# A change to a kernel

A Trainium2 kernel in raw Bass. Each change is traced through the code before it is run; then its result is given, and at the end why.

## The inputs

From the reference program:

~~~python
kernel_name = 'mk_adj_ffn_d4_adj_r2_86b6fa'
~~~

The reference program's inputs, by name, type and shape:

~~~text
x: float32 [1354, 256]
adj: float32 [1354, 1354]
L0_gnn_W: float32 [256, 256]
L0_gnn_b: float32 [256]
L0_ffn_Wg: float32 [256, 8]
L0_ffn_W1: float32 [8, 256, 512]
L0_ffn_b1: float32 [8, 512]
L0_ffn_W2: float32 [8, 512, 256]
L0_ffn_b2: float32 [8, 256]
L1_ffn_gate_w: float32 [8, 256]
L1_ffn_gate_b: float32 [8]
L1_ffn_sw1: float32 [2, 1024, 256]
L1_ffn_sb1: float32 [2, 1024]
L1_ffn_sw2: float32 [2, 256, 1024]
L1_ffn_sb2: float32 [2, 256]
L1_ffn_rw1: float32 [8, 1024, 256]
L1_ffn_rb1: float32 [8, 1024]
L1_ffn_rw2: float32 [8, 256, 1024]
L1_ffn_rb2: float32 [8, 256]
L2_gnn_W_node: float32 [256, 256]
L2_gnn_b_node: float32 [256]
L2_gnn_K: float32 [4, 256, 256]
L2_gnn_A_self: float32 [4, 256]
L2_gnn_A_neigh: float32 [4, 256]
L2_ffn_in_proj_w: float32 [1024, 256]
L2_ffn_conv_w: float32 [512, 1, 4]
L2_ffn_conv_b: float32 [512]
L2_ffn_x_proj_w: float32 [48, 512]
L2_ffn_dt_proj_w: float32 [512, 16]
L2_ffn_dt_proj_b: float32 [512]
L2_ffn_A_log: float32 [512, 16]
L2_ffn_D_skip: float32 [512]
L2_ffn_out_proj_w: float32 [256, 512]
L2_ffn_moe_w1: float32 [2, 512, 256]
L2_ffn_moe_b1: float32 [2, 512]
L2_ffn_moe_w2: float32 [2, 256, 512]
L2_ffn_moe_b2: float32 [2, 256]
L3_gnn_W_sa: float32 [256, 256]
L3_gnn_a_sa: float32 [1, 512]
L3_gnn_W_gcnb: float32 [256, 256]
L3_gnn_b_gcnb: float32 [256]
L3_gnn_Wa: float32 [1, 512]
L3_gnn_ba: float32 [1]
L3_gnn_Wb: float32 [1, 512]
L3_gnn_bb: float32 [1]
L3_ffn_Wr: float32 [256, 8]
L3_ffn_W1: float32 [8, 256, 1024]
L3_ffn_b1: float32 [8, 1024]
L3_ffn_W2: float32 [8, 1024, 256]
L3_ffn_b2: float32 [8, 256]
~~~

## The kernel

This version passes the check below. Parts that the changes do not touch are left out, as marked.

~~~python
from contextlib import ExitStack
import concourse.bass as bass
from concourse import mybir
F32 = mybir.dt.float32
F16 = mybir.dt.float16
ALU = mybir.AluOpType
ACT = mybir.ActivationFunctionType
AX_X = mybir.AxisListType.X
P = 128
N = 1354
D = 256
KD = D // P
NT = -(-N // P)
LAST = N - (NT - 1) * P
CW = 512
NC = -(-N // CW)
TPC = CW // P
XC = D + 4
DI = 512
DB = DI // P
DS = 16
DR = 16
TAPS = 4
MW = 452
MN = NC * MW
EPS = 1e-5
NEG = -10000000000.0
H_BANKS, Y_BANKS = 4, 2
CHUNK_W = [min(CW, N - c * CW) for c in range(NC)]
CHUNK_T = [range(c * TPC, min((c + 1) * TPC, NT)) for c in range(NC)]
def rows(t):
    return P if t < NT - 1 else LAST
FFN = {"f0": (8, 4), "f1": (10, 8), "f2": (2, 4), "f3": (8, 8)}
T_ITEMS = KD * NC
STAGES = [
# ... lines 36 to 56 left out
Y_END = _y
LOADS0 = {"f0": 0, "f1": 8, "f2": 18, "f3": 20}
XS, WS, HS = 256.0, 256.0, 64.0
PIECE = 1024
PIECES = {k: 2 * fb * KD * P // PIECE for k, (_, fb) in FFN.items()}
PIECE0, ITEM0 = {}, {}
_p = _i = 0
for _name, (_e, _fb) in FFN.items():
    PIECE0[_name], ITEM0[_name] = _p, _i
    _p, _i = _p + _e * PIECES[_name], _i + _e * NC * _fb
X_SPLIT0 = {"f0": 0, "f1": 1, "f2": 2, "f3": 3}
LN = {n: i for i, n in enumerate(["g0", "f0", "g1", "f1", "g2", "m_a", "m_b", "f2", "g3", "f3"])}
GROUPS = [range(0, 2 * TPC), range(2 * TPC, NT)]
GROUP_C = [range(0, 2), range(2, NC)]
J_GROUPS = [(0, 6), (6, NT)]
def ln_count(ln, g):
    if ln in ("m_a", "m_b"):
        return 2 * LN["m_a"] + 2 * g + (1 if ln == "m_a" else 2)
    return 2 * LN[ln] + g + 1
GATE = {"f0": 0, "f1": 1, "f3": 2}
DMA = 16
def build(nc, a, out):
    ctx = ExitStack()
    with ctx:
        def sb(name, shape):
            return ctx.enter_context(nc.sbuf_tensor(name, shape, F32))
        def sb16(name, shape):
            return ctx.enter_context(nc.sbuf_tensor(name, shape, F16))
        def sem(name):
            return ctx.enter_context(nc.semaphore(name))
# ... lines 87 to 90 left out
        wparts = sb16("wparts", [P, 2, 2, 2, 8 * D])
# ... lines 92 to 94 left out
        work = sb("work", [P, 2 * NT * CW])
        V = sb("V", [P, NT * XC])
# ... lines 97 to 100 left out
        before = sb("before", [P, 64])
# ... lines 102 to 110 left out
        mds = sb("mds", [P, DB])
        malog = sb("malog", [P, DB * DS])
        mA = sb("mA", [P, DB * DS])
        carry = sb("carry", [P, DB * DS])
# ... lines 115 to 155 left out
        xs = adjT[:, 0:DB * MN].rearrange("p (d n) -> p d n", d=DB)
        o = DB * MN
        delta, u, zg = [adjT[:, o + i * DB * MW:o + (i + 1) * DB * MW].rearrange("p (d n) -> p d n", d=DB)
                        for i in range(3)]
        o += 3 * DB * MW
        mwin = adjT[:, o:o + KD * 1024].rearrange("p (k n) -> p k n", k=KD)
        mwx = adjT[:, o + 2048:o + 2048 + DB * 48].rearrange("p (k n) -> p k n", k=DB)
        mwdt = adjT[0:DR, o + 2240:o + 2240 + DI]
        mwo = adjT[:, o + 2752:o + 2752 + DB * D].rearrange("p (k n) -> p k n", k=DB)
        xcp = [work[:, i * 1360:i * 1360 + TAPS - 1 + MN] for i in range(2)]
        cacc = [work[:, (2 + i) * 1360:(2 + i) * 1360 + MN] for i in range(2)]
        q = DB * MW
        dA = [work[:, i * q:(i + 1) * q].rearrange("p (d n) -> p d n", d=DB) for i in range(2)]
        hC = [work[:, (2 + i) * q:(3 + i) * q].rearrange("p (d n) -> p d n", d=DB) for i in range(2)]
        dBx = work[:, 4 * q:5 * q].rearrange("p (d n) -> p d n", d=DB)
        hS = work[:, 5 * q:6 * q].rearrange("p (d n) -> p d n", d=DB)
        dbc = row[0:48, 0:MN]
        xh = V[:, 0:NT * D].rearrange("p (j n) -> p j n", j=NT)
        XB = xT[:, 0:NT * D].rearrange("p (j n) -> p j n", j=NT)
        psH = [ctx.enter_context(nc.psum_tensor(f"psH{i}", [P, 512], F32)) for i in range(H_BANKS)]
        psY = [ctx.enter_context(nc.psum_tensor(f"psY{i}", [P, 512], F32)) for i in range(Y_BANKS)]
        psM = [ctx.enter_context(nc.psum_tensor(f"psM{i}", [P, 512], F32)) for i in range(2)]
        psB, psC = psY, psM
        x_in = sem("x_in")
        adj_in = [sem(f"adj_in{j}") for j in range(NT)]
# ... lines 181 to 190 left out
        w_hi = sem("w_hi")
        w_split = sem("w_split")
# ... lines 193 to 223 left out
        fin_ready = sem("fin_ready")
        fin_sig = sem("fin_sig")
        act_chain = sem("act_chain")
        pad_zero = sem("pad_zero")
        conv_done = sem("conv_done")
        xs_ready = sem("xs_ready")
        sp_ready = sem("sp_ready")
        m_dA = sem("m_dA")
        m_bc = sem("m_bc")
        m_hc = sem("m_hc")
        m_acc = sem("m_acc")
        m_dbc = sem("m_dbc")
        m_chain = sem("m_chain")
        m_y = sem("m_y")
        out_done = sem("out_done")
        block = ctx.enter_context(nc.Block())
        @block.sync
        def _(sp):
            sp.dma_start(x[:, :, :], a["x"]).then_inc(x_in, DMA)
            sp.dma_start(ident[:, :], a["ident"]).then_inc(ident_in, DMA)
            sp.dma_start(g0w, a["g0w"]).then_inc(g0_in, DMA)
            for j in range(NT):
                sp.dma_start(adj3[:, j, :], a["adj"][:, j, :]).then_inc(adj_in[j], DMA)
            def load_expert(stage_, e, slot, q):
                k, n = stage_[1], PIECES[stage_]
                fb = FFN[stage_][1]
                sp.dma_start(b1[:, slot, 0:fb], a[f"b1_{k}"][bass.ds(e, 1)].rearrange("a p f -> (a p) f")).then_inc(b_in[slot], DMA)
                sp.dma_start(b2[:, slot, :], a[f"b2_{k}"][bass.ds(e, 1)].broadcast_to([P, D])).then_inc(b_in[slot], DMA)
                for i in range(n):
                    w = a[f"w{1 + i // (n // 2)}_{k}"][bass.ds(e, 1)].rearrange("a p f -> (a p) f")
                    o_ = i % (n // 2) * PIECE
                    sp.wait_ge(w_split, q + (i + 1))
                    sp.dma_start(stage[:, i % 2, :], w[:, o_:o_ + PIECE]).then_inc(st_in[i % 2], DMA)
            def load_first(stage_, before_stage):
                for s in range(2):
                    if before_stage:
                        n = FFN[before_stage][0]
                        sp.wait_ge(y_used, Y_BANKS + Y0[before_stage] + NT * (n - 1 + s))
                    load_expert(stage_, s, s, PIECE0[stage_] + s * PIECES[stage_])
            def load_rest(stage_):
                n = FFN[stage_][0]
                with sp.Fori(1, n // 2) as pair:
                    for s in range(2):
                        sp.wait_ge(y_used, pair * 2 * NT + (Y_BANKS + Y0[stage_] + NT * (s - 1)))
                        load_expert(stage_, pair * 2 + s, s, pair * (2 * PIECES[stage_]) + (PIECE0[stage_] + s * PIECES[stage_]))
            load_first("f0", None)
            load_rest("f0")
            load_first("f1", "f0")
            load_rest("f1")
            load_first("f2", "f1")
            load_first("f3", "f2")
            load_rest("f3")
            sp.wait_ge(y_used, Y_BANKS + Y_END)
            sp.dma_start(out[0:(NT - 1) * P, :].rearrange("(t p) d -> p t d", p=P), x[:, 0:NT - 1, :]).then_inc(out_done, DMA)
            sp.dma_start(out[(NT - 1) * P:N, :], x[0:LAST, NT - 1, :]).then_inc(out_done, DMA)
            sp.wait_ge(out_done, 2 * DMA)
        @block.gpsimd
        def _(pool):
            n_const = 0
            for dst, key in ((before[:, :], "before"), (wgate[:, :, :, :], "wgate"),
                             (bnode[:, :], "bnode"), (mcw[:, :, :], "mcw"), (mcb[:, :], "mcb"), (mdb[:, :], "mdb"),
                             (mds[:, :], "mds"), (malog[:, :], "malog")):
                pool.dma_start(dst, a[key]).then_inc(const_in, DMA)
                n_const += 1
            for dst, key, w in ((bias0[:, :], "bias0", D), (bias3[:, :], "bias3", D), (bgate[:, :], "bgate", 8), (bab[:, :], "bab", 2)):
                pool.dma_start(dst, a[key].broadcast_to([P, w])).then_inc(const_in, DMA)
                n_const += 1
            assert n_const == N_CONST
            pool.wait_ge(part_done, 1)
            pool.wait_ge(y_used, Y_BANKS + Y0["f0"])
            pool.partition_all_reduce(nB, cnt, P, bass.bass_isa.ReduceOp.add).then_inc(all_done, 1)
            pool.partition_all_reduce(row[:, 0:N], mxp, P, bass.bass_isa.ReduceOp.max).then_inc(all_done, 1)
            pool.dma_start(g2n, a["g2n"]).then_inc(gw_in, DMA)
            pool.wait_ge(y_used, Y_BANKS + Y0["g2"])
            pool.dma_start(g2k, a["g2k"]).then_inc(gk_in, DMA)
            pool.wait_ge(blk_exp, 2 * NC)
            for dst, key in ((mwin, "mwin"), (mwx, "mwx"), (mwdt, "mwdt"), (mwo, "mwo")):
                pool.dma_start(dst, a[key]).then_inc(mw_in, DMA)
            pool.wait_ge(y_used, Y_BANKS + Y0["f2"])
            pool.dma_start(adjT[:, :], a["adj"].rearrange("p j n -> p (j n)")).then_inc(adj_again, DMA)
            pool.wait_ge(y_used, Y_BANKS + Y0["g3"])
            for dst, key in ((g3t, "g3t"), (g3a, "g3a"), (g3l[:, :, 0:D + 2], "g3l"), (g3r[:, :, 0:D], "g3sa"),
                             (g3r[:, :, D + 2:D + 4], "g3x")):
                pool.dma_start(dst, a[key]).then_inc(gw_in, DMA)
            pool.wait_ge(adj_again, DMA)
        @block.tensor
        def _(pe):
            pe.sem_inc(y_done, 1)
            pe.wait_ge(ident_in, DMA)
            def transposes(src, stage, ln):
                i = H0[stage]
                for g, chunks in enumerate(GROUP_C):
                    pe.wait_ge(ln_out, ln_count(ln, g))
                    for c in chunks:
                        for k in range(KD):
                            pe.wait_ge(h_used, i + 1)
                            for n, t in enumerate(CHUNK_T[c]):
                                last = nc.tensor.transpose(psH[i % H_BANKS][:, n * P:(n + 1) * P],
                                                           src[:, t, k * P:(k + 1) * P], ident[:, :])
                            last.then_inc(h_done, 1)
                            i += 1
                pe.wait_ge(h_used, H_BANKS + i)
            def gate_logits(stage):
                g = GATE[stage]
                for t in range(NT):
                    for k in range(KD):
                        last = nc.tensor.matmul(psM[0][:, t * 8:(t + 1) * 8], xT3[:, k, t * P:(t + 1) * P],
                                                wgate[:, g, k, :], start=(k == 0), stop=(k == KD - 1))
                last.then_inc(g_done, 1)
            def ffn(stage):
# ... lines 334 to 338 left out
                def body(pair):
                    def hidden(s, c):
                        for f in range(fb):
                            i = (s * NC + c) * fb + f
                            pe.wait_ge(h_used, pair * per_h + (h0 + i + 1))
                            for k in range(KD):
                                for wq, xq in parts:
                                    last = nc.tensor.matmul(psH[(h0 + i) % H_BANKS][:, 0:CHUNK_W[c]],
                                                            wparts[:, s, 0, wq, (k * fb + f) * P:(k * fb + f + 1) * P],
                                                            x16[xq][:, k, c * CW:c * CW + CHUNK_W[c]],
                                                            start=(k == wq == xq == 0), stop=(k == KD - 1 and wq == 1))
                            last.then_inc(h_done, 1)
                    def output(s, c):
                        pe.wait_ge(h_split, pair * (per_h // 2) + (2 + (i0 + (s * NC + c + 1) * fb) // 2))
                        for n, t in enumerate(CHUNK_T[c]):
                            i = s * NT + t
                            pe.wait_ge(y_used, pair * per_y + (y0 + i + 1))
                            for f in range(fb):
                                for hq, wq in parts:
                                    last = nc.tensor.matmul(psY[(y0 + i) % Y_BANKS][0:rows(t), 0:D],
                                                            hT[fb][(s * NC + c) % 2][hq][:, f, n * P:n * P + rows(t)],
                                                            wparts[:, s, 1, wq, f * D:(f + 1) * D],
                                                            start=(f == hq == wq == 0), stop=(f == fb - 1 and hq == 1))
                            last.then_inc(y_done, 1)
                    order = [(s, c) for s in range(2) for c in range(NC)]
                    for n, (s, c) in enumerate(order):
                        if c == 0:
                            pe.wait_ge(w_split, pair * per_w + (2 + PIECE0[stage] + s * PIECES[stage] + PIECES[stage] // 2))
                        hidden(s, c)
                        if c == 0:
                            pe.wait_ge(w_split, pair * per_w + (2 + PIECE0[stage] + (s + 1) * PIECES[stage]))
                        if n:
                            output(*order[n - 1])
# ... lines 372 to 375 left out
                body(experts // 2 - 1)
            def attend(y, tiles, src, off, values, cols, built=None, before=0):
                for t in tiles:
                    pe.wait_ge(y_used, y + 1)
                    for j in range(NT):
                        if built is not None and t == tiles[0] and j in (J_GROUPS[0][0], J_GROUPS[1][0]):
                            pe.wait_ge(built, before + 1 + (j > 0))
                        last = nc.tensor.matmul(psY[y % Y_BANKS][0:rows(t), 0:cols],
                                                src[0:rows(j), j, t * P - off:t * P - off + rows(t)],
                                                values[0:rows(j), j, 0:cols], start=(j == 0), stop=(j == NT - 1))
                    last.then_inc(y_done, 1)
                    y += 1
                return y
            def project(y, src3, w3, blocks, cols):
                for t in range(NT):
                    pe.wait_ge(y_used, y + 1)
                    for k in range(blocks):
                        last = nc.tensor.matmul(psY[y % Y_BANKS][0:rows(t), 0:cols], src3[:, k, t * P:t * P + rows(t)],
                                                w3[:, k, 0:cols], start=(k == 0), stop=(k == blocks - 1))
                    last.then_inc(y_done, 1)
                    y += 1
                return y
# ... lines 398 to 457 left out
            with pe.Fori(0, NC) as c:
                i = H0["mamba_scan"]
                for d in range(DB):
                    pe.wait_ge(h_used, c * (2 * DB) + (i + 1))
                    if d == 0:
                        pe.wait_ge(m_y, c + 1)
                        pe.wait_ge(m_dbc, c + 1)
                    nc.tensor.matmul(psH[i % H_BANKS][:, 0:MW], mwdt[:, d * P:(d + 1) * P], dbcc[0:DR, :],
                                     start=True, stop=True).then_inc(h_done, 1)
                    i += 1
                for d in range(DB):
                    pe.wait_ge(h_used, c * (2 * DB) + (i + 1))
                    for k in range(KD):
                        last = nc.tensor.matmul(psH[i % H_BANKS][:, 0:MW], mwin[:, k, DI + d * P:DI + (d + 1) * P],
                                                xT3[:, k, bass.ds(c * MW, MW)], start=(k == 0), stop=(k == KD - 1))
                    last.then_inc(h_done, 1)
                    i += 1
                pe.wait_ge(h_used, c * (2 * DB) + (H_BANKS + i))
                def spread(n):
                    pe.wait_ge(m_hc, c * DS + (n + 1))
                    nc.tensor.matmul(psB[n % 2][:, 0:MW], ident[0:48, DR + n:DR + n + 1].broadcast_to([48, P]),
                                     dbcc[:, :], start=True, stop=True)
                    nc.tensor.matmul(psC[n % 2][:, 0:MW], ident[0:48, DR + DS + n:DR + DS + n + 1].broadcast_to([48, P]),
                                     dbcc[:, :], start=True, stop=True).then_inc(m_bc, 1)
                spread(0)
                spread(1)
                for n in range(DS):
                    pe.wait_ge(m_hc, c * DS + (n + 3))
                    for d in range(DB):
                        last = nc.tensor.matmul(psH[(H0["mamba_scan"] + d) % H_BANKS][:, 0:MW], ident[:, :], hC[n % 2][:, d, :],
                                                start=(n == 0), stop=(n == DS - 1))
                    last.then_inc(m_acc, 1)
                    if n + 2 < DS:
                        spread(n + 2)
            pe.wait_ge(m_y, NC + 1)
            project(Y0["mamba_out"], xs, mwo, DB, D)
            transposes(xh, "t_f2", "f2")
            ffn("f2")
            transposes(xn, "g3", "g3")
            pe.wait_ge(gw_in, 6 * DMA)
            for k2 in range(KD):
                for k in range(KD):
                    last = nc.tensor.matmul(psM[0][:, 2 * k2:2 * k2 + 2], g3t[:, k, k2 * P:(k2 + 1) * P], g3a[:, k, :],
# ... lines 501 to 515 left out
            y = attend(y, range(NT), adj3, 0, V3, D + 2)
            for c in range(NC):
                y = attend(y, CHUNK_T[c], block3[c % 2], c * CW, xn, D + 1, blk, 2 * (NC + c))
            transposes(V3, "t_f3", "f3")
            gate_logits("f3")
            ffn("f3")
        @block.scalar
        def _(act):
            act.sem_inc(h_used, H_BANKS)
            n_own = [0]
            def own(ins):
                n_own[0] += 1
                ins.then_inc(act_chain, 1)
                act.wait_ge(act_chain, n_own[0])
            def ln_root(ln, groups=(0, 1)):
                for g in groups:
                    i = slice(GROUPS[g][0], GROUPS[g][-1] + 1)
                    act.wait_ge(ln_var, ln_count(ln, g))
                    nc.scalar.activation(std[:, i], var[:, i], ACT.Sqrt).then_inc(ln_std, 1)
            def take(i, dst, width, func=ACT.Copy, rows_=P, **kw):
                act.wait_ge(h_done, i + 1)
                nc.scalar.activation(dst, psH[i % H_BANKS][0:rows_, 0:width], func, **kw).then_inc(h_used, 1)
            def take_transposes(stage, split=False):
                i = H0[stage]
                for c in range(NC):
                    for k in range(KD):
                        w = len(CHUNK_T[c]) * P
                        if split:
                            act.wait_ge(h_done, i + 1)
                            last = nc.scalar.activation(x16[0][:, k, c * CW:c * CW + w], psH[i % H_BANKS][:, 0:w], ACT.Copy, scale=XS)
                            last.then_inc(x_hi, 1)
                        take(i, xT3[:, k, c * CW:c * CW + w], w)
                        i += 1
            def weights_hi(stage_, pair, e, i):
                n = PIECES[stage_]
                q = PIECE0[stage_] + e * n + i
                act.wait_ge(st_in[i % 2], pair * (n * DMA) + (q // 2 + 1) * DMA)
                dst = wparts[:, e % 2, i // (n // 2), 0, i % (n // 2) * PIECE:(i % (n // 2) + 1) * PIECE]
                nc.scalar.activation(dst, stage[:, i % 2, :], ACT.Copy, scale=WS).then_inc(w_hi, 1)
            def first_weights_hi(stage_, half):
                for i in range(2 * half, min(2 * half + 2, PIECES[stage_])):
                    weights_hi(stage_, 0, 0, i)
            def gate_exp(stage, scale):
                act.wait_ge(g_shift, GATE[stage] + 1)
                nc.scalar.activation(pr[:, :, :], lg[:, :, :], ACT.Exp, scale=scale).then_inc(g_exp, 1)
            def ffn(stage_, func, middle=None):
                experts, fb = FFN[stage_]
                h0, i0 = H0[stage_], ITEM0[stage_]
                def body(pair, last_pair):
                    for s in range(2):
                        act.wait_ge(b_in[s], pair * (2 * DMA) + 2 * DMA * (LOADS0[stage_] // 2 + 1))
                        for c in range(NC):
                            for f in range(fb):
                                i = (s * NC + c) * fb + f
                                if f % 2 == 0:
                                    act.wait_ge(h_split, pair * (NC * fb) + ((i0 + i) // 2 + 1))
                                act.wait_ge(h_done, pair * (2 * NC * fb) + (h0 + i + 1))
                                nc.scalar.activation(hraw[:, (i0 + i) % 4, 0:CHUNK_W[c]], psH[(h0 + i) % H_BANKS][:, 0:CHUNK_W[c]],
                                                     func, bias=b1[:, s, f:f + 1], scale=1.0 / (XS * WS)).then_inc(h_used, 1)
# ... lines 575 to 585 left out
            first_weights_hi("f0", 0)
            act.wait_ge(deg_max, 1)
            nc.scalar.activation(dsq[:, :], dinv[:, :], ACT.Sqrt).then_inc(deg_root, 1)
            ln_root("f0")
# ... lines 590 to 592 left out
            def head_norms():
                act.wait_ge(all_done, 1)
                nc.scalar.activation(nB, nB, ACT.Sqrt).then_inc(cnt_root, 1)
            ffn("f0", ACT.Gelu_apprx_tanh, head_norms)
# ... lines 597 to 610 left out
            for c in range(NC):
                for g, (j0, j1) in enumerate(J_GROUPS):
                    act.wait_ge(blk_raw, 2 * c + g + 1)
                    b = block3[c % 2][:, j0:j1, 0:CHUNK_W[c]]
                    nc.scalar.activation(b, b, ACT.Exp).then_inc(blk_exp, 1)
# ... lines 616 to 622 left out
            def silu_of(d):
                act.wait_ge(conv_done, d + 1)
                nc.scalar.activation(xs[:, d, :], cacc[d % 2], ACT.Silu, bias=mcb[:, d:d + 1]).then_inc(xs_ready, 1)
            act.wait_ge(pad_zero, 1)
            for d in range(DB):
                if d >= 2:
# ... lines 629 to 631 left out
                    i += 1
            silu_of(DB - 2)
            silu_of(DB - 1)
            for c in range(NC):
                take(i, dbc[:, c * MW:(c + 1) * MW], MW, rows_=48)
                i += 1
            act.wait_ge(h_used, H_BANKS + i)
            mA3 = mA[:, :].rearrange("p (n d) -> p n d", d=DB)
            PER = 4
            with act.Fori(0, NC) as c:
                i = H0["mamba_scan"]
                act.wait_ge(m_y, c + 1)
                nc.scalar.activation(dbcc[:, :], dbc[:, bass.ds(c * MW, MW)], ACT.Copy).then_inc(m_dbc, 1)
                for d in range(DB):
                    act.wait_ge(h_done, c * (2 * DB) + (i + d + 1))
                    nc.scalar.activation(delta[:, d, :], psH[(i + d) % H_BANKS][:, 0:MW], ACT.Abs, bias=mdb[:, d:d + 1])\
                        .then_inc(act_chain, 1)
                    nc.scalar.activation(u[:, d, :], psH[(i + d) % H_BANKS][:, 0:MW], ACT.Relu, bias=mdb[:, d:d + 1])\
                        .then_inc(h_used, 1)
                act.wait_ge(act_chain, c * DB + (n_own[0] + DB))
                nc.scalar.activation(delta[:, :, :], delta[:, :, :], ACT.Exp, scale=-1.0).then_inc(sp_ready, 1)
                for d in range(DB):
                    act.wait_ge(h_done, c * (2 * DB) + (i + DB + d + 1))
                    nc.scalar.activation(zg[:, d, :], psH[(i + DB + d) % H_BANKS][:, 0:MW], ACT.Silu).then_inc(h_used, 1)
                act.wait_ge(m_chain, c * M_CHAIN + (len(LOG1P) + 1))
                for n in range(DS):
                    act.wait_ge(m_hc, c * DS + (n + 1))
                    for d in range(DB):
                        last = nc.scalar.activation(dA[n % 2][:, d, :], delta[:, d, :], ACT.Exp, scale=mA3[:, n, d:d + 1])
                    last.then_inc(m_dA, 1)
            n_own[0] += NC * DB
            first_weights_hi("f2", 0)
            ln_root("f2")
            take_transposes("t_f2", split=True)
            first_weights_hi("f2", 1)
            ffn("f2", ACT.Relu)
            ln_root("g3")
            take_transposes("g3")
            for c in range(NC):
                take(H0["g3"] + T_ITEMS + c, row[:, c * CW:c * CW + CHUNK_W[c]], CHUNK_W[c])
            for c in range(NC):
                for g, (j0, j1) in enumerate(J_GROUPS):
                    act.wait_ge(blk_raw, 2 * (NC + c) + g + 1)
                    b = block3[c % 2][:, j0:j1, 0:CHUNK_W[c]]
                    nc.scalar.activation(b, b, ACT.Exp, scale=-1.0).then_inc(blk_exp, 1)
                if c == 1:
                    act.wait_ge(za_ready, 1)
                    nc.scalar.activation(sig[:, :, :], sig[:, :, :], ACT.Sigmoid).then_inc(za_sig, 1)
            first_weights_hi("f3", 0)
            act.wait_ge(fin_ready, 1)
            nc.scalar.activation(XB[:, 0:2 * TPC, :], XB[:, 0:2 * TPC, :], ACT.Sigmoid).then_inc(fin_sig, 1)
            ln_root("f3", (0,))
            act.wait_ge(fin_ready, 2)
            nc.scalar.activation(XB[:, 2 * TPC:NT - 1, :], XB[:, 2 * TPC:NT - 1, :], ACT.Sigmoid)
            nc.scalar.activation(XB[0:LAST, NT - 1, :], XB[0:LAST, NT - 1, :], ACT.Sigmoid).then_inc(fin_sig, 1)
# ... lines 687 to 692 left out
        def _(dve):
# ... lines 694 to 699 left out
            tt, ts, stt = nc.vector.tensor_tensor, nc.vector.tensor_scalar, nc.vector.scalar_tensor_tensor
            def own(ins):
                n_own[0] += 1
                ins.then_inc(chain, 1)
                dve.wait_ge(chain, n_own[0])
            def ln_stats(src, g):
                i = slice(GROUPS[g][0], GROUPS[g][-1] + 1)
                for t in GROUPS[g]:
                    last = nc.vector.bn_stats(st[:, t, :], src[:, t, 0:D])
                own(last)
                for t in GROUPS[g]:
                    last = nc.vector.bn_aggr(mv[:, t, :], st[:, t, :])
                own(last)
                ts(var[:, i], mv[:, i, 1], EPS, None, ALU.add).then_inc(ln_var, 1)
            n_ln = [0]
            def ln_apply(src, dst, g):
                i = slice(GROUPS[g][0], GROUPS[g][-1] + 1)
                n_ln[0] += 1
                dve.wait_ge(ln_std, n_ln[0])
                own(nc.vector.reciprocal(rstd[:, i], std[:, i]))
                for t in GROUPS[g]:
                    last = ts(dst[:, t, 0:D], src[:, t, 0:D], mv[:, t, 0:1], rstd[:, t:t + 1], ALU.subtract, ALU.mult)
                last.then_inc(ln_out, 1)
                dve.wait_ge(ln_out, n_ln[0])
            def layernorm(src, dst):
                for g in (0, 1):
                    ln_stats(src, g)
                    ln_apply(src, dst, g)
            def finish_and_normalise(consume, settled, src, dst):
                for t in GROUPS[0]:
                    consume(t)
                settled(GROUPS[0][-1])
                ln_stats(src, 0)
                consume(GROUPS[1][0])
                ln_apply(src, dst, 0)
                for t in GROUPS[1][1:]:
                    consume(t)
                settled(NT - 1)
                ln_stats(src, 1)
                ln_apply(src, dst, 1)
            def weights_lo(stage_, pair, e, i):
                n = PIECES[stage_]
                dve.wait_ge(w_hi, pair * (2 * n) + (PIECE0[stage_] + e * n + i + 1))
                hi, lo = (wparts[:, e % 2, i // (n // 2), q, i % (n // 2) * PIECE:(i % (n // 2) + 1) * PIECE] for q in range(2))
                stt(lo, stage[:, i % 2, :], WS, hi, ALU.mult, ALU.subtract).then_inc(w_split, 1)
            def first_weights_lo(stage_, half):
                for i in range(2 * half, min(2 * half + 2, PIECES[stage_])):
                    weights_lo(stage_, 0, 0, i)
            def split_x(stage_):
                dve.wait_ge(x_hi, T_ITEMS * (X_SPLIT0[stage_] + 1))
                dve.wait_ge(h_used, H_BANKS + H0["t_" + stage_] + T_ITEMS)
                stt(x16[1], xT3, XS, x16[0], ALU.mult, ALU.subtract).then_inc(x_split, 1)
            def all_taken(stage):
                dve.wait_ge(y_used, Y_BANKS + Y0[stage])
            def wide(ap, n, w):
                return ap.unsqueeze(1).broadcast_to([P, n, w])
# ... lines 756 to 759 left out
                def per_token(v):
                    return v[:, :].unsqueeze(2).broadcast_to([P, NT, 8])
# ... lines 762 to 790 left out
                    def gate(g, s, t):
                        return g[0:rows(t), t, bass.ds(pair * 2 + s, 1)]
                    def split(s, c):
                        w = CHUNK_W[c]
                        for f in range(0, fb, 2):
                            i = (s * NC + c) * fb + f
                            raw = hraw[:, (i0 + i) % 4:(i0 + i) % 4 + 2, 0:w]
                            hi, lo = (hT[fb][(s * NC + c) % 2][q][:, f:f + 2, 0:w] for q in range(2))
                            dve.wait_ge(h_used, pair * (2 * NC * fb) + (H_BANKS + h0 + i + 2))
                            ts(hi, raw, HS, None, ALU.mult).then_inc(h_hi, 1)
                            dve.wait_ge(h_hi, pair * (NC * fb) + ((i0 + i) // 2 + 1))
                            stt(lo, raw, HS, hi, ALU.mult, ALU.subtract).then_inc(h_split, 1)
# ... lines 803 to 863 left out
            def take0(t):
                r, y = rows(t), y_g0 + t
                dve.wait_ge(y_done, y + 2)
                stt(tmp[0:r, t % 2, :], psY[y % Y_BANKS][0:r, 0:D], dinv[0:r, t:t + 1], bias0[0:r, :], ALU.mult, ALU.add).then_inc(y_used, 1)
                dve.wait_ge(y_used, Y_BANKS + y + 1)
                own(stt(x[0:r, t, :], tmp[0:r, t % 2, :], 0.0, x[0:r, t, :], ALU.max, ALU.add))
# ... lines 870 to 873 left out
            def normalise_x(add, settled):
                done = TPC
                def consume(t):
                    if t >= done:
                        add(t)
                finish_and_normalise(consume, settled, x, xn)
            def head_norms():
                dve.wait_ge(all_done, 2)
                dve.wait_ge(cnt_root, 1)
                own(ts(nB, nB, 1e-12, None, ALU.max))
                own(nc.vector.reciprocal(nB, nB))
            ffn("f0", normalise_x, head_norms)
            own(nc.vector.memset(xn[:, :, D:XC], 1.0))
            def block1(c):
                w = CHUNK_W[c]
                for j0, j1 in J_GROUPS:
                    b, av = block3[c % 2][:, j0:j1, 0:w], adj3[:, j0:j1, c * CW:c * CW + w]
                    own(stt(b, av, 0.0, wide(nB[:, c * CW:c * CW + w], j1 - j0, w), ALU.is_gt, ALU.mult))
                    tt(b, b, av, ALU.add).then_inc(blk, 1)
            def take1(t):
                r, y = rows(t), Y0["g1"] + t
                if t == TPC:
                    block1(2)
                    first_weights_lo("f1", 0)
                dve.wait_ge(y_done, y + 2)
                own(nc.vector.reciprocal(rc[0:r, t % 2, 0:1], psY[y % Y_BANKS][0:r, D:D + 1]))
                stt(x[0:r, t, :], psY[y % Y_BANKS][0:r, 0:D], rc[0:r, t % 2, 0:1], x[0:r, t, :], ALU.mult, ALU.add).then_inc(y_used, 1)
            block1(0)
            block1(1)
# ... lines 903 to 910 left out
            own(tt(g2k[:, 0], g2k[:, 0], g2k[:, 3], ALU.add))
            ts(g2k[:, 0], g2k[:, 0], 0.25, None, ALU.mult).then_inc(kmean, 1)
            own(ts(row[:, 0:N], row[:, 0:N], -1.0, 1.0, ALU.mult, ALU.add))
            own(ts(row[:, 0:N], row[:, 0:N], NEG, None, ALU.mult))
            def block2(c):
                w = CHUNK_W[c]
                for j0, j1 in J_GROUPS:
                    b = block3[c % 2][:, j0:j1, 0:w]
                    own(ts(b, adj3[:, j0:j1, c * CW:c * CW + w], -1.0, 1.0, ALU.mult, ALU.add))
                    stt(b, b, NEG, wide(row[:, c * CW:c * CW + w], j1 - j0, w), ALU.mult, ALU.subtract).then_inc(blk_raw, 1)
            def take2(t):
                if t == TPC:
                    block2(2)
                r, y = rows(t), Y0["g2"] + NT + t
                dve.wait_ge(y_done, y + 2)
                own(nc.vector.reciprocal(rc[0:r, 0, 0:1], psY[y % Y_BANKS][0:r, D:D + 1]))
                ts(tmp[0:r, 0, :], psY[y % Y_BANKS][0:r, 0:D], rc[0:r, 0, 0:1], 0.0, ALU.mult, ALU.max).then_inc(y_used, 1)
                dve.wait_ge(y_used, Y_BANKS + y + 1)
                own(tt(x[0:r, t, :], tmp[0:r, 0, :], x[0:r, t, :], ALU.add))
# ... lines 930 to 956 left out
            for d in range(DB):
                dve.wait_ge(h_used, H_BANKS + H0["mamba_in"] + T_ITEMS + (d + 1) * NC)
                if d >= 2:
                    dve.wait_ge(xs_ready, d - 1)
                acc, src = cacc[d % 2], xcp[d % 2]
                own(ts(acc, src[:, 0:MN], mcw[:, d, 0:1], None, ALU.mult))
                for k in range(1, TAPS):
                    ins = stt(acc, src[:, k:k + MN], mcw[:, d, k:k + 1], acc, ALU.mult, ALU.add)
                    if k < TAPS - 1:
                        own(ins)
                    else:
                        ins.then_inc(conv_done, 1)
            with dve.Fori(0, NC) as c:
                m = [0]
                def mown(ins):
                    m[0] += 1
                    ins.then_inc(m_chain, 1)
                    dve.wait_ge(m_chain, c * M_CHAIN + m[0])
                dve.wait_ge(sp_ready, c + 1)
                mown(ts(dBx, delta[:, :, :], LOG1P[-1], None, ALU.mult))
                for coef in LOG1P[-2::-1]:
                    mown(stt(dBx, dBx, coef, delta[:, :, :], ALU.add, ALU.mult))
                mown(tt(delta[:, :, :], dBx, u[:, :, :], ALU.add))
                mown(tt(u[:, :, :], delta[:, :, :], xs[:, :, bass.ds(c * MW, MW)], ALU.mult))
                for n in range(DS):
                    dve.wait_ge(m_bc, c * DS + (n + 1))
                    mown(tt(dBx, u[:, :, :], wide(psB[n % 2][:, 0:MW], DB, MW), ALU.mult))
                    dve.wait_ge(m_dA, c * DS + (n + 1))
                    for d in range(DB):
                        last = nc.vector.tensor_tensor_scan(hS[:, d, :], dA[n % 2][:, d, :], dBx[:, d, :],
                                                            carry[:, n * DB + d:n * DB + d + 1], ALU.mult, ALU.add)
                    mown(last)
                    nc.vector.tensor_copy(carry[:, n * DB:(n + 1) * DB], hS[:, :, MW - 1])
                    if n >= 2:
                        dve.wait_ge(m_acc, c * DS + (n - 1))
                    tt(hC[n % 2], hS, wide(psC[n % 2][:, 0:MW], DB, MW), ALU.mult).then_inc(m_hc, 1)
                dve.wait_ge(m_acc, c * DS + DS)
                for d in range(DB):
                    last = stt(dBx[:, d, :], xs[:, d, bass.ds(c * MW, MW)], mds[:, d:d + 1],
                               psH[(H0["mamba_scan"] + d) % H_BANKS][:, 0:MW], ALU.mult, ALU.add)
                mown(last)
                tt(xs[:, :, bass.ds(c * MW, MW)], dBx, zg[:, :, :], ALU.mult).then_inc(m_y, 1)
                assert m[0] == M_CHAIN
            first_weights_lo("f2", 0)
            def take_m(t):
                r, y = rows(t), Y0["mamba_out"] + t
                dve.wait_ge(y_done, y + 2)
                tt(xh[0:r, t, :], psY[y % Y_BANKS][0:r, 0:D], xh[0:r, t, :], ALU.add).then_inc(y_used, 1)
            finish_and_normalise(take_m, lambda t: dve.wait_ge(y_used, Y_BANKS + Y0["mamba_out"] + t + 1), xh, xh)
            own(nc.vector.memset(gates[:, :, 0:2], 0.5))
            own(tt(x[:, :, :], x[:, :, :], xn[:, :, 0:D], ALU.add))
# ... lines 1008 to 1028 left out
            def block3_(c):
                w = CHUNK_W[c]
                for j0, j1 in J_GROUPS:
                    b = block3[c % 2][:, j0:j1, 0:w]
                    own(tt(b, wide(row[:, c * CW:c * CW + w], j1 - j0, w), xn[:, j0:j1, D + 1:D + 2].broadcast_to([P, j1 - j0, w]), ALU.add))
                    stt(b, b, 0.01, b, ALU.mult, ALU.max).then_inc(blk_raw, 1)
            def mask3(c):
                w = CHUNK_W[c]
                for g, (j0, j1) in enumerate(J_GROUPS):
                    b = block3[c % 2][:, j0:j1, 0:w]
                    dve.wait_ge(blk_exp, 2 * (NC + c) + g + 1)
                    stt(b, adj3[:, j0:j1, c * CW:c * CW + w], 0.0, b, ALU.not_equal, ALU.mult).then_inc(blk, 1)
            ya = y
            def take_b(tiles):
                for t in tiles:
                    r, y = rows(t), ya + t
                    dve.wait_ge(y_done, y + 2)
                    tt(sig[0:r, t, :], psY[y % Y_BANKS][0:r, D:D + 2], xn[0:r, t, D + 2:D + 4], ALU.add)
                    tt(XB[0:r, t, :], psY[y % Y_BANKS][0:r, 0:D], bias3[0:r, :], ALU.add).then_inc(y_used, 1)
            def take_a(t):
                r, y = rows(t), ya + NT + t
                dve.wait_ge(y_done, y + 2)
                ts(XB[0:r, t, :], XB[0:r, t, :], sig[0:r, t, 1:2], None, ALU.mult)
                own(ts(rc[0:r, t % 2, 0:1], psY[y % Y_BANKS][0:r, D:D + 1], EPS, None, ALU.add))
                own(nc.vector.reciprocal(rc[0:r, t % 2, 1:2], rc[0:r, t % 2, 0:1]))
                own(ts(rc[0:r, t % 2, 0:1], rc[0:r, t % 2, 1:2], sig[0:r, t, 0:1], None, ALU.mult))
                stt(XB[0:r, t, :], psY[y % Y_BANKS][0:r, 0:D], rc[0:r, t % 2, 0:1], XB[0:r, t, :], ALU.mult, ALU.add).then_inc(y_used, 1)
            own(nc.vector.memset(sig[:, :, :], 0.0))
            block3_(0)
# ... lines 1058 to 1094 left out
            def add_rest(add, settled):
                for t in range(TPC, NT):
                    add(t)
            ffn("f3", add_rest)
N_CONST = 12
LOG1P = (1.0, -0.4999950151678741, 0.33319271342508366, -0.24844369892516138, 0.1911143108072622,
         -0.13674769705756462, 0.07836166802050314, -0.02958850739350184, 0.005253457797072649)
M_CHAIN = len(LOG1P) + 2 + 2 * DS + 1
def kernel(**inputs):
# ... lines 1104 to 1108 left out
    def blocks(w, axis=0):
        return np.moveaxis(w.reshape(w.shape[0] // P, P, *w.shape[1:]), 0, 1)
    def experts(w):
        e, r, n = w.shape
        return w.reshape(e, r // P, P, n).transpose(0, 2, 1, 3).reshape(e, P, r // P * n)
    def hidden_bias(b):
        e, n = b.shape
        return b.reshape(e, n // P, P).transpose(0, 2, 1)
# ... lines 1117 to 1122 left out
    arrays = {
        "x": blocks(xp), "adj": blocks(adj),
        "ident": np.eye(P, dtype=f),         "before": np.tile(np.tril(np.ones((8, 8), f), -1).reshape(1, 64), (P, 1)),
# ... lines 1126 to 1150 left out
    for name, v in arrays.items():
        v = np.ascontiguousarray(v)
        feed[f"in_{name}"] = v
        args[name] = nc.dram_tensor(f"in_{name}", v.shape, F32, kind="ExternalInput").ap()
    out = nc.dram_tensor("out", (N, D), F32, kind="ExternalOutput").ap()
# ... lines 1156 to 1159 left out
~~~

## The check

Each version is built for the chip and then run in the instruction-level simulator with its race detector on. The run must end, and the outputs must be finite and agree with the reference within bounds. A version can fail by a data race, a semaphore race, a deadlock, NaN or inf, wrong values, a read of memory that it has not written, or a refusal by the build. The simulator fills memory that was never written with NaN and refuses most reads of bytes that still belong to an earlier tile.

## Change 1, to the kernel above

~~~diff
--- before.py
+++ after.py
@@ -21,6 +21,7 @@
 DS = 16
 DR = 16
 TAPS = 4
+VB = 2
 MW = 452
 MN = NC * MW
 EPS = 1e-5
@@ -167,8 +168,12 @@
         q = DB * MW
         dA = [work[:, i * q:(i + 1) * q].rearrange("p (d n) -> p d n", d=DB) for i in range(2)]
         hC = [work[:, (2 + i) * q:(3 + i) * q].rearrange("p (d n) -> p d n", d=DB) for i in range(2)]
-        dBx = work[:, 4 * q:5 * q].rearrange("p (d n) -> p d n", d=DB)
-        hS = work[:, 5 * q:6 * q].rearrange("p (d n) -> p d n", d=DB)
+        dBx0 = work[:, 4 * q:5 * q].rearrange("p (d n) -> p d n", d=DB)
+        hS0 = work[:, 5 * q:6 * q].rearrange("p (d n) -> p d n", d=DB)
+        free = wparts[:, :, :, :, :].rearrange("p s w q n -> p (s w q n)").bitcast(F32)
+        dBx = [dBx0, free[:, 0:q].rearrange("p (d n) -> p d n", d=DB)]
+        hS = [hS0, free[:, q:2 * q].rearrange("p (d n) -> p d n", d=DB)]
+        Bs, Cs = [[free[:, 2 * q + (2 * i + j) * MW:2 * q + (2 * i + j + 1) * MW] for i in range(3)] for j in range(2)]
         dbc = row[0:48, 0:MN]
         xh = V[:, 0:NT * D].rearrange("p (j n) -> p j n", j=NT)
         XB = xT[:, 0:NT * D].rearrange("p (j n) -> p j n", j=NT)
@@ -230,7 +235,11 @@
         sp_ready = sem("sp_ready")
         m_dA = sem("m_dA")
         m_bc = sem("m_bc")
+        m_bcs = sem("m_bcs")
+        m_db = sem("m_db")
+        m_h = sem("m_h")
         m_hc = sem("m_hc")
+        m_hcp = sem("m_hcp")
         m_acc = sem("m_acc")
         m_dbc = sem("m_dbc")
         m_chain = sem("m_chain")
@@ -299,6 +308,27 @@
             pool.wait_ge(blk_exp, 2 * NC)
             for dst, key in ((mwin, "mwin"), (mwx, "mwx"), (mwdt, "mwdt"), (mwo, "mwo")):
                 pool.dma_start(dst, a[key]).then_inc(mw_in, DMA)
+            pool.sem_inc(m_hcp, 2)
+            mul = nc.gpsimd.tensor_tensor
+            def every(ap):
+                return ap.rearrange("p (o n) -> p o n", o=1).broadcast_to([P, DB - VB, MW])
+            pool.wait_ge(w_hi, PIECE0["f2"])
+            pool.wait_ge(w_split, 2 + PIECE0["f2"])
+            with pool.Fori(0, NC) as c:
+                def times_b(n):
+                    pool.wait_ge(m_bcs, c * DS + (n + 3))
+                    if n >= 2:
+                        pool.wait_ge(m_h, c * DS + (n - 1))
+                    mul(dBx[n % 2][:, VB:DB, :], u[:, VB:DB, :], every(Bs[n % 3]), ALU.mult).then_inc(m_db, 1)
+                pool.wait_ge(m_chain, c * M_CHAIN + (len(LOG1P) + 2))
+                times_b(0)
+                for n in range(DS):
+                    if n + 1 < DS:
+                        times_b(n + 1)
+                    pool.wait_ge(m_h, c * DS + (n + 1))
+                    if n >= 2:
+                        pool.wait_ge(m_acc, c * DS + (n - 1))
+                    mul(hC[n % 2][:, VB:DB, :], hS[n % 2][:, VB:DB, :], every(Cs[n % 3]), ALU.mult).then_inc(m_hcp, 1)
             pool.wait_ge(y_used, Y_BANKS + Y0["f2"])
             pool.dma_start(adjT[:, :], a["adj"].rearrange("p j n -> p (j n)")).then_inc(adj_again, DMA)
             pool.wait_ge(y_used, Y_BANKS + Y0["g3"])
@@ -474,7 +504,7 @@
                     i += 1
                 pe.wait_ge(h_used, c * (2 * DB) + (H_BANKS + i))
                 def spread(n):
-                    pe.wait_ge(m_hc, c * DS + (n + 1))
+                    pe.wait_ge(m_bcs, c * DS + (n + 1))
                     nc.tensor.matmul(psB[n % 2][:, 0:MW], ident[0:48, DR + n:DR + n + 1].broadcast_to([48, P]),
                                      dbcc[:, :], start=True, stop=True)
                     nc.tensor.matmul(psC[n % 2][:, 0:MW], ident[0:48, DR + DS + n:DR + DS + n + 1].broadcast_to([48, P]),
@@ -482,13 +512,14 @@
                 spread(0)
                 spread(1)
                 for n in range(DS):
+                    if n + 2 < DS:
+                        spread(n + 2)
+                    pe.wait_ge(m_hcp, c * DS + (n + 3))
                     pe.wait_ge(m_hc, c * DS + (n + 3))
                     for d in range(DB):
                         last = nc.tensor.matmul(psH[(H0["mamba_scan"] + d) % H_BANKS][:, 0:MW], ident[:, :], hC[n % 2][:, d, :],
                                                 start=(n == 0), stop=(n == DS - 1))
                     last.then_inc(m_acc, 1)
-                    if n + 2 < DS:
-                        spread(n + 2)
             pe.wait_ge(m_y, NC + 1)
             project(Y0["mamba_out"], xs, mwo, DB, D)
             transposes(xh, "t_f2", "f2")
@@ -522,6 +553,7 @@
         @block.scalar
         def _(act):
             act.sem_inc(h_used, H_BANKS)
+            act.sem_inc(m_bcs, 2)
             n_own = [0]
             def own(ins):
                 n_own[0] += 1
@@ -638,6 +670,7 @@
             act.wait_ge(h_used, H_BANKS + i)
             mA3 = mA[:, :].rearrange("p (n d) -> p n d", d=DB)
             PER = 4
+            act.wait_ge(w_split, 2 + PIECE0["f2"])
             with act.Fori(0, NC) as c:
                 i = H0["mamba_scan"]
                 act.wait_ge(m_y, c + 1)
@@ -653,13 +686,26 @@
                 for d in range(DB):
                     act.wait_ge(h_done, c * (2 * DB) + (i + DB + d + 1))
                     nc.scalar.activation(zg[:, d, :], psH[(i + DB + d) % H_BANKS][:, 0:MW], ACT.Silu).then_inc(h_used, 1)
+                def take_bc(n):
+                    act.wait_ge(m_bc, c * DS + (n + 1))
+                    if n >= 3:
+                        act.wait_ge(m_hc, c * DS + n)
+                        act.wait_ge(m_hcp, c * DS + n)
+                    nc.scalar.activation(Bs[n % 3], psB[n % 2][:, 0:MW], ACT.Copy)
+                    nc.scalar.activation(Cs[n % 3], psC[n % 2][:, 0:MW], ACT.Copy).then_inc(m_bcs, 1)
+                take_bc(0)
+                take_bc(1)
                 act.wait_ge(m_chain, c * M_CHAIN + (len(LOG1P) + 1))
                 for n in range(DS):
                     act.wait_ge(m_hc, c * DS + (n + 1))
-                    for d in range(DB):
+                    for d in reversed(range(DB)):
                         last = nc.scalar.activation(dA[n % 2][:, d, :], delta[:, d, :], ACT.Exp, scale=mA3[:, n, d:d + 1])
                     last.then_inc(m_dA, 1)
+                    if n + 2 < DS:
+                        take_bc(n + 2)
             n_own[0] += NC * DB
+            act.wait_ge(m_y, NC + 1)
+            act.wait_ge(m_hcp, NC * DS + 2)
             first_weights_hi("f2", 0)
             ln_root("f2")
             take_transposes("t_f2", split=True)
@@ -966,36 +1012,54 @@
                         own(ins)
                     else:
                         ins.then_inc(conv_done, 1)
+            dve.wait_ge(w_hi, PIECE0["f2"])
             with dve.Fori(0, NC) as c:
                 m = [0]
-                def mown(ins):
+                def fire(ins):
                     m[0] += 1
                     ins.then_inc(m_chain, 1)
-                    dve.wait_ge(m_chain, c * M_CHAIN + m[0])
+                    return m[0]
+                def mown(ins):
+                    dve.wait_ge(m_chain, c * M_CHAIN + fire(ins))
                 dve.wait_ge(sp_ready, c + 1)
-                mown(ts(dBx, delta[:, :, :], LOG1P[-1], None, ALU.mult))
+                poly = dBx[0]
+                mown(ts(poly, delta[:, :, :], LOG1P[-1], None, ALU.mult))
                 for coef in LOG1P[-2::-1]:
-                    mown(stt(dBx, dBx, coef, delta[:, :, :], ALU.add, ALU.mult))
-                mown(tt(delta[:, :, :], dBx, u[:, :, :], ALU.add))
+                    mown(stt(poly, poly, coef, delta[:, :, :], ALU.add, ALU.mult))
+                mown(tt(delta[:, :, :], poly, u[:, :, :], ALU.add))
                 mown(tt(u[:, :, :], delta[:, :, :], xs[:, :, bass.ds(c * MW, MW)], ALU.mult))
+                def times_b(n):
+                    dve.wait_ge(m_bcs, c * DS + (n + 3))
+                    return fire(tt(dBx[n % 2][:, 0:VB, :], u[:, 0:VB, :], wide(Bs[n % 3], VB, MW), ALU.mult))
+                def scan(n, d):
+                    return nc.vector.tensor_tensor_scan(hS[n % 2][:, d, :], dA[n % 2][:, d, :], dBx[n % 2][:, d, :],
+                                                        carry[:, n * DB + d:n * DB + d + 1], ALU.mult, ALU.add)
+                own_b = times_b(0)
                 for n in range(DS):
-                    dve.wait_ge(m_bc, c * DS + (n + 1))
-                    mown(tt(dBx, u[:, :, :], wide(psB[n % 2][:, 0:MW], DB, MW), ALU.mult))
                     dve.wait_ge(m_dA, c * DS + (n + 1))
-                    for d in range(DB):
-                        last = nc.vector.tensor_tensor_scan(hS[:, d, :], dA[n % 2][:, d, :], dBx[:, d, :],
-                                                            carry[:, n * DB + d:n * DB + d + 1], ALU.mult, ALU.add)
-                    mown(last)
-                    nc.vector.tensor_copy(carry[:, n * DB:(n + 1) * DB], hS[:, :, MW - 1])
+                    dve.wait_ge(m_db, c * DS + (n + 1))
+                    dve.wait_ge(m_hcp, c * DS + (n + 1))
+                    for d in range(VB, DB):
+                        last = scan(n, d)
+                    last.then_inc(m_h, 1)
+                    dve.wait_ge(m_chain, c * M_CHAIN + own_b)
+                    for d in range(VB):
+                        last = scan(n, d)
+                    own_h = fire(last)
+                    if n + 1 < DS:
+                        own_b = times_b(n + 1)
+                    dve.wait_ge(m_h, c * DS + (n + 1))
+                    dve.wait_ge(m_chain, c * M_CHAIN + own_h)
+                    nc.vector.tensor_copy(carry[:, n * DB:(n + 1) * DB], hS[n % 2][:, :, MW - 1])
                     if n >= 2:
                         dve.wait_ge(m_acc, c * DS + (n - 1))
-                    tt(hC[n % 2], hS, wide(psC[n % 2][:, 0:MW], DB, MW), ALU.mult).then_inc(m_hc, 1)
+                    tt(hC[n % 2][:, 0:VB, :], hS[n % 2][:, 0:VB, :], wide(Cs[n % 3], VB, MW), ALU.mult).then_inc(m_hc, 1)
                 dve.wait_ge(m_acc, c * DS + DS)
                 for d in range(DB):
-                    last = stt(dBx[:, d, :], xs[:, d, bass.ds(c * MW, MW)], mds[:, d:d + 1],
+                    last = stt(dBx[0][:, d, :], xs[:, d, bass.ds(c * MW, MW)], mds[:, d:d + 1],
                                psH[(H0["mamba_scan"] + d) % H_BANKS][:, 0:MW], ALU.mult, ALU.add)
                 mown(last)
-                tt(xs[:, :, bass.ds(c * MW, MW)], dBx, zg[:, :, :], ALU.mult).then_inc(m_y, 1)
+                tt(xs[:, :, bass.ds(c * MW, MW)], dBx[0], zg[:, :, :], ALU.mult).then_inc(m_y, 1)
                 assert m[0] == M_CHAIN
             first_weights_lo("f2", 0)
             def take_m(t):
~~~

### Trace

1. The diff, hunk by hunk.
- `VB = 2`: a new constant that splits DB=4 into blocks 0–1 and 2–3.
- Views: `dBx` and `hS` become pairs. The second members, three `Bs` and three `Cs`, lie in `wparts` bitcast to F32 (`free`).
- Semaphores: `m_bcs`, `m_db`, `m_h`, `m_hcp`.
- Pool: `m_hcp` += 2, then a loop of B and C products for blocks 2–3.
- PE: `spread` waits on `m_bcs`. It moves ahead of the accumulation, which now also waits on `m_hcp`.
- ACT: `m_bcs` += 2, `take_bc` copies psB/psC to SBUF, dA order is reversed, and there are new waits around the loop.
- DVE: split products, scans by halves, `fire` without a wait.

2. Do the views fit and stay apart? q = 4*452 = 1808. `free` uses 2q + 6*452 = 3616 + 2712 = 6328 floats. `wparts` holds 2*2*2*2048 = 16384 f16, or 8192 floats. For j=0 and j=1 the offsets 2q+(2i+j)*452 interleave: Bs at 0, 904, 1808; Cs at 452, 1356, 2260. None overlap. No allocation grows. The bitcast halves a contiguous even last dimension.

3. Who still uses `wparts` at the first trip? Pool waits `w_hi >= PIECE0["f2"]` and `w_split >= 2 + PIECE0["f2"]`, so all f0 and f1 pieces are written. PE reads of f1 weights end before its f1 `y_done` increments, which DVE consumed. Pool waited `y_used` up to g2. ACT writes Bs only after `m_bc`, a later PE increment, and matmuls complete in program order by the Trainium skill's TensorE page. DVE waits `w_hi`; PE already waited for DVE's own lo writes before those f1 `y_done` increments, which DVE consumed. Nothing live is left there.

4. Who refills `wparts` afterwards? `first_weights_hi("f2", 0)` now follows `act.wait_ge(m_y, NC + 1)` and `act.wait_ge(m_hcp, NC * DS + 2)`. m_y reaches 4 only at the last DVE product, and m_hcp reaches 50 only after Pool's 48th C product. All readers of hS[1], Bs and Cs are then finished. The lo half waits on `w_hi`. Closed.

5. Does M_CHAIN still hold? The polynomial gives 9, delta 10, u 11. `times_b` fires 1+15 = 16, scans fire 16, the last stt 1: 44. M_CHAIN = 9+2+32+1 = 44, so the assert holds. ACT waits for c*44+10 (delta), Pool for c*44+11 (u). Both match.

6. PSUM reuse. m_bcs starts at 2. spread(0) waits 1 and spread(1) waits 2. spread(2) waits 3, which is take_bc(0), the reader of banks n%2=0. At a middle trip, spread(8) waits 9, take_bc(6). At c=1, spread(0) waits 17 = take_bc(14), same parity; spread(1) waits 18 = take_bc(15). ACT reads only after m_bc of that n. The increment sits on the Cs copy, behind the Bs copy in a strict FIFO. `project` on psY waits m_y=4, after DVE consumed the last m_bcs. No bank meets two engines.

7. Bs/Cs slots, three deep. take_bc(3) waits m_hc >= 3 and m_hcp >= 3: with the starting 2, C product 0 is done on both engines. (The DVE start of 2 is in omitted lines; the retained PE wait n+3 needs it.) Pool's times_b(0) also ended, because `m_db` gated the DVE scan that raised `m_h`, which Pool waited on before that C product. At c=1 take_bc(0) reuses slot 0, last held by n=15. ACT passed m_y >= 2, which follows m_acc=16, which PE raised after m_hcp and m_hc for n=15. Ordered.

8. dBx pairs. Pool times_b(2) waits m_h >= 1, scan(0) of blocks 2–3. At n=15 it waits 14, scan(13). The DVE half times_b(n+1) comes after iteration n-1 waited its own_h, so scan(n-1) on blocks 0–1 is finished. `poly` is dBx[0]: Pool's times_b(0) waits chain 11, after the delta instruction that last reads it. The end stt overwrites dBx[0] after n=15, when scan(14) is complete. At c=1 the old final product has been passed through m_y, ACT and sp_ready. Each RAW has `m_db` or `m_chain >= own_b`.

9. hS pairs and carry. scan(n) overwrites hS[n%2]. Pool's read of n-2: DVE waits m_hcp >= c*16+n+1, which is exactly C product n-2. For n=15, c=0 that is 16 = 2+14. DVE's carry copy and C product n-2 have no direct wait; is that a WAR? Iteration n-1 waits own_h of a later DVE instruction in the FIFO, so they are complete. The copy of n itself waits both m_h and own_h before reading hS and overwriting the carry that the scans read. A question worth asking, and those two waits answer it.

10. hC and dA. Both hC writers wait m_acc >= c*16+n-1 for n>=2, accumulation n-2. For n=0 at c>0, Pool's chain wait follows the DVE wait for m_acc = 16c. PE waits m_hcp and m_hc >= n+3, both halves of n. dA(n) waits m_hc >= n+1, C product n-2 on DVE, which follows all four scans. Pool's first hC write overlaps the old cacc: ACT's silu precedes sp_ready, which precedes chain 11.

11. Can the engines block each other? At trip n: ACT writes dA(n), then take_bc(n+2) needs spread(n+2) and C product n-1. PE's spread(n+2) follows accumulation n-1, which needs the same products n-1. DVE's product n-1 needs dA(n-1) and Bs(n), taken at ACT trip n-2. Pool's times_b(n) needs take_bc(n) and m_h of n-2, and its product n-1 needs scan(n-1), whose m_db is raised earlier by Pool. Every edge points to an earlier trip or an earlier item. At n=0, take_bc(2) needs take_bc(0) only. At n=14 and 15 there is no further spread or take_bc, on PE and ACT alike. The next c starts through m_y. Pool's sem_inc of 2 comes after waits satisfied by g2 work, independent of the loop. No cycle.

12. Semaphore sources. m_bcs comes only from ACT, m_hcp and m_db only from Pool, m_h only from DVE. Each counts upward without a clear. Loop counts per c are 16 for all four.

13. Legality. Pool touches u, Bs, Cs, dBx, hS and hC, all SBUF; PSUM is forbidden to it and psB/psC are read by ACT instead. `every` gives [P,2,452], matching blocks 2:4; `wide(..., VB, MW)` gives the same for 0:2. Pool never reads what another Pool instruction wrote, so the GPSIMD warning about cores does not bite. All views start at partition 0. The arithmetic is unchanged fp32 with a Copy between, and dA's reversed order still ends with the increment on its last instruction.

14. Weighing: no fault was found. The riskiest new access is the scratch in `wparts`, above all the Bs/Cs slot reuse by two readers. It is closed by `act.wait_ge(m_hcp, c * DS + n)` beside the m_hc wait, and at the end by `act.wait_ge(m_y, NC + 1)` and `act.wait_ge(m_hcp, NC * DS + 2)`. The remaining doubt is builder behaviour for the bitcast view and the omitted lines. The forecast is that the version passes.

Verdict before the run: it passes the check (chance of passing: 88 in 100).

### Result

The version passed the check.

## Why change 1 passed

A near version failed with a data race:

~~~text
RaceCondition: Single-core race (core 0)
WRITE(wparts) without proper synchronization with prior op WRITE(wparts) which is Activation instruction #816, but this WRITE is only synchronized with Activation instructions through #811.
Prior Instruction I-8799 : ACT Activation wait:S[st_in0]>=464 out=[dt.float16@wparts_set:[[16384, 128], [1, 1024]]] in=[dt.float32@stage_set:[[2048, 128], [1, 1024]], 0, 256, 0] func=ActivationFunctionType.Copy  update:S[w_hi]++1
[cut]
~~~

From that version to this one:

~~~diff
--- before.py
+++ after.py
@@ -313,4 +313,6 @@
             def every(ap):
                 return ap.rearrange("p (o n) -> p o n", o=1).broadcast_to([P, DB - VB, MW])
+            pool.wait_ge(w_hi, PIECE0["f2"])
+            pool.wait_ge(w_split, 2 + PIECE0["f2"])
             with pool.Fori(0, NC) as c:
                 def times_b(n):
@@ -669,4 +671,5 @@
             mA3 = mA[:, :].rearrange("p (n d) -> p n d", d=DB)
             PER = 4
+            act.wait_ge(w_split, 2 + PIECE0["f2"])
             with act.Fori(0, NC) as c:
                 i = H0["mamba_scan"]
@@ -702,4 +705,6 @@
                         take_bc(n + 2)
             n_own[0] += NC * DB
+            act.wait_ge(m_y, NC + 1)
+            act.wait_ge(m_hcp, NC * DS + 2)
             first_weights_hi("f2", 0)
             ln_root("f2")
@@ -1008,4 +1013,5 @@
                     else:
                         ins.then_inc(conv_done, 1)
+            dve.wait_ge(w_hi, PIECE0["f2"])
             with dve.Fori(0, NC) as c:
                 m = [0]
~~~

The easiest break is the handover of `wparts` back to weights after it served as scan scratch. Scalar finishes its last `dA` on a wait that only covers C product 13, so it can reach `first_weights_hi("f2", 0)` while Vector and Pool still work on the last trips.

The near version did this. Its message names an Activation write that waited `S[st_in0]>=464`. 464 is 29*16, and `q // 2 + 1` = 29 on slot 0 gives q = 56 = `PIECE0["f2"]`, the first f2 piece. It covers 1024 f16 from offset 0, which is floats 0 to 511 of `free`.

The message does not name the second writer. The only scan scratch there is blocks 0 and 1 of `dBx[1]`; Pool's half starts at float 904 and `hS[1]` at 1808. So the racing write is very likely Vector's `times_b(n + 1)` for n = 14.

Here `act.wait_ge(m_y, NC + 1)` holds Scalar until Vector's last product, which is later in Vector's queue than every scratch access there. `act.wait_ge(m_hcp, NC * DS + 2)` does the same for Pool's 48 products. Rule, from the message and code: a write must be ordered by a semaphore against another engine's write to the same bytes.

The trace in hindsight. The forecast was right. Step 4 decided it: it took the refill at `first_weights_hi("f2", 0)` and closed it with both waits, m_y at 4 and m_hcp at 50. It spoke mainly of readers; the near run shows a write against a write, which the same m_y wait orders. Step 3 leaned on left-out f1 and g2 lines, and steps 4, 6 and 7 on left-out starting counts of m_y and m_hc. The pass settles the doubt about the `bitcast` view for the build; it says nothing about the chip, which was not run.

To carry over. When a scan loop borrows a weight buffer as scratch, check that the engine which refills it afterwards waits for the last write and read by every other engine in the loop, not only for its own last instruction.
